# A change to a kernel

A Trainium2 kernel in raw Bass. Each change is traced through the code before it is run; then its result is given, and at the end why.

## The inputs

The reference program's inputs, by name, type and shape:

~~~text
x: float32 [8, 256, 128]
ctx_512: float32 [8, 64, 64]
g_xattn: float32 [1]
g_ffn: float32 [1]
L0_xattn_Wk: float32 [128, 128]
L0_xattn_bk: float32 [128]
L0_xattn_Wq: float32 [128, 128]
L0_xattn_bq: float32 [128]
L0_xattn_Wv: float32 [128, 128]
L0_xattn_bv: float32 [128]
L0_xattn_Wck: float32 [64, 128]
L0_xattn_bck: float32 [128]
L0_xattn_Wcq: float32 [128, 128]
L0_xattn_bcq: float32 [128]
L0_xattn_Wcv: float32 [64, 128]
L0_xattn_bcv: float32 [128]
L0_xattn_Wp: float32 [128, 128]
L0_xattn_bp: float32 [128]
L0_ffn_Wr: float32 [128, 8]
L0_ffn_br: float32 [8]
L0_ffn_ln_g: float32 [128]
L0_ffn_ln_b: float32 [128]
L0_ffn_W1: float32 [8, 128, 512]
L0_ffn_b1: float32 [8, 512]
L0_ffn_W2: float32 [8, 512, 128]
L0_ffn_b2: float32 [8, 128]
~~~

## The kernel

This version passes the check below. Parts that the changes do not touch are left out, as marked.

~~~python
from contextlib import ExitStack
import concourse.bass as bass
from concourse import mybir
ALU = mybir.AluOpType
ACT = mybir.ActivationFunctionType
AX_X = mybir.AxisListType.X
F32 = mybir.dt.float32
BF16 = mybir.dt.bfloat16
I32 = mybir.dt.int32
U32 = mybir.dt.uint32
P = 128
B = 8
T = 256
TC = 64
C = 128
H = 16
D = C // H
NP = H // 2
NT = B * T // P
E = 8
F = 512
FC = F // P
SCALE = float(D) ** -0.5
EPS = 1e-5
NEG = -1e30
R = 2 * D
NS = 2
SHIFT = 3 * R
QROWS, KROWS = 4 * R, 3 * R
QRUNS = [(0, 0, 4 * R), (4 * R, 0, 2 * R), (6 * R, 0, R)]
KRUNS = [(0, 0, 3 * R), (4 * R, R, 2 * R), (6 * R, 2 * R, R)]
XW = 2 * C + 2
DEAD = 1 << 20
RING = 3
VW = 48
NBLK = NT + E - 1
STRIDE = B * T + P
NSLOT = E * STRIDE + P
U = 6
NRT = 16
def build(nc, a, out):
    nchunk = 4
    CT = 4
    with ExitStack() as ctx:
        def sb(name, shape, dt=F32):
            return ctx.enter_context(nc.sbuf_tensor(name, shape, dt))
        def sem(name):
            return ctx.enter_context(nc.semaphore(name))
        def buf(b):
            return int(isinstance(b, int) and b == B - 2)
        def dram(name, shape, dt):
            return nc.dram_tensor(name, shape, dt, kind="Internal").ap()
        ps_all = ctx.enter_context(nc.psum_tensor("ps_all", [P, 8 * 512], F32))
        def pb(i, n=1):
            return ps_all[:, 512 * i:512 * (i + n)]
        q_scr = dram("q_scr", [B, 2, QROWS, NP * T], BF16)
        k_scr = dram("k_scr", [B, KROWS, NP * T], BF16)
        kc_scr = dram("kc_scr", [KROWS, NP * B * TC], BF16)
# ... lines 59 to 64 left out
        K = sb("K", [P, RING, NP, 2, T], BF16)
        K0 = sb("K0", [P, NP * T], BF16)
        QQ = sb("QQ", [P, RING, 2, NP, T], BF16)
# ... lines 68 to 74 left out
        before = sb("before", [P, P], BF16)
# ... lines 76 to 118 left out
        M = sb("M", [P, P])
# ... lines 120 to 135 left out
        rs = sb("rs", [P, 4, 2])
# ... lines 137 to 167 left out
        def part(width, n):
            found = [flat[:, at[0] + width * i:at[0] + width * i + width] for i in range(n)]
            at[0] += width * n
            return found
# ... lines 172 to 212 left out
        s_kcpad = sem("context_keys_padded")
        s_ldq = sem("queries_loaded")
        s_ldk = sem("keys_loaded")
        s_pad = sem("keys_padded")
# ... lines 217 to 245 left out
        s_zr = sem("ffn_rstd_step")
# ... lines 247 to 250 left out
        s_lg = sem("logits_done")
        s_xn = sem("expert_input_done")
        s_rt = sem("routing_step")
        s_ge = sem("gate_exp_done")
        s_rkp = sem("ranks_counted")
        s_slot = sem("slots_done")
        s_sc = [sem("tokens_scattered"), sem("tokens_scattered_b")]
# ... lines 258 to 275 left out
        NLD = 3
        def dead_slots(eng, experts):
            eng.wait_ge(s_slot, 1)
            for e in experts:
                row = eng.value_load(fill_i[0:1, e:e + 1], min_val=0, max_val=E * STRIDE)
                eng.dma_start(xs_scr[bass.ds(row, P)], zrow[:]).then_inc(s_dead, 16)
        @block.sync
        def _(sp):
            for c in range(nchunk):
                sp.dma_start(x_sb[:, CT * c:CT * c + CT, :],
                             a["x"][CT * P * c:CT * P * (c + 1)].rearrange("(t p) c -> p t c", p=P)).then_inc(s_x[c], 16)
                if c == 0:
                    for dst, src in weights:
                        sp.dma_start(dst, src).then_inc(s_w, 16)
            for dst, src in ((w1[:], a["w1"].rearrange("e p f -> p e f")),
                             (w2[:], a["w2"].rearrange("e (k p) c -> p e k c", p=P))):
                sp.dma_start(dst, src).then_inc(s_ew, 16)
            sp.wait_ge(s_zero, 1)
            for ty in range(2):
                sp.dma_start(q_scr[:, ty, SHIFT:QROWS, :].rearrange("b r t -> r b t"),
                             zrows[0:R].unsqueeze(1).to_broadcast([R, B, NP * T])).then_inc(s_init, 16)
            def write_context_keys():
                sp.wait_ge(s_kcp, 4)
                sp.dma_start(kc_scr.rearrange("(i r) (n t) -> (r n) i t", i=3, n=NP), cpiece).then_inc(s_kcw, 16)
            def load_context_keys():
                sp.wait_ge(s_kcw, 16)
                for run in KRUNS:
                    sp.dma_start(Kc0[run[0]:run[0] + run[2]], kc_scr[run[1]:run[1] + run[2]]).then_inc(s_kcl, 16)
            def write_pieces(c):
                for j in range(3):
                    sp.wait_ge(s_p3, 3 * c + j + 1)
                    for bb in range(2):
                        b = 2 * c + bb
                        dst = k_scr[b] if j == 1 else q_scr[b, j // 2, 0:SHIFT]
                        sp.dma_start(dst.rearrange("(i r) (n t) -> (r n) i t", i=3, n=NP),
                                     piece[c % 2][:, j, :, bb * T:(bb + 1) * T]).then_inc(s_pw[c], 16)
            def load(b):
                if not isinstance(b, int) or b >= 1:
                    sp.wait_ge(s_ldq, 16 * NLD * b)
                    sp.sem_inc(s_stand_sp, 1)
                    sp.wait_ge(s_ldk, 16 * NLD * b)
                    sp.sem_inc(s_stand_sp, 1)
                for run in QRUNS:
                    sp.dma_start(QQ[run[0]:run[0] + run[2], bass.ds(b % RING, 1)].rearrange("r o y n t -> r (o y) (n t)"),
                                 q_scr[bass.ds(b, 1), :, run[1]:run[1] + run[2], :]
                                 .rearrange("o y r t -> r (o y) t")).then_inc(s_ldq, 16)
                if not isinstance(b, int) or b >= 1:
                    sp.wait_ge(s_pad, 2 * b)
                    sp.sem_inc(s_stand_sp, 1)
                for run in KRUNS:
                    sp.dma_start(K0[run[0]:run[0] + run[2], :],
                                 k_scr[bass.ds(b, 1), run[1]:run[1] + run[2]].rearrange("o r t -> r (o t)")
                                 ).then_inc(s_ldk, 16)
            def shifts(hf, b, half):
                sp.wait_ge(s_n2, hf + 1)
                sp.sem_inc(s_stand_sp, 1)
                sp.dma_start(m_scr[bass.ds(hf, 1)].rearrange("o i r q -> r (o i) q"), shift[:]).then_inc(s_mw, 16)
                sp.wait_ge(s_mw, 16 * (hf + 1))
                sp.sem_inc(s_stand_sp, 1)
                sp.dma_start(QQ[SHIFT:SHIFT + 2 * NS, bass.ds(b % RING, 1), :, 4 * half:4 * half + 4, :]
                             .rearrange("i o y n t -> i (o y) (n t)"),
                             m_scr[bass.ds(hf, 1)].rearrange("o i (h y r) q -> (o i h) y (r q)", h=2, y=2)
                             ).then_inc(s_mr, 16)
                sp.wait_ge(s_mr, 16 * (hf + 1))
                sp.sem_inc(s_stand_sp, 1)
            write_pieces(0)
            write_context_keys()
            sp.wait_ge(s_init, 32)
            sp.wait_ge(s_zero, 4)
            sp.wait_ge(s_pw[0], 16 * 6)
            load(0)
            write_pieces(1)
            load_context_keys()
            write_pieces(2)
            sp.wait_ge(s_zero, 12)
            load(1)
            write_pieces(3)
            for c in range(1, nchunk):
                sp.wait_ge(s_pw[c], 16 * 6)
            load(2)
            sp.wait_ge(s_io, 4)
            sp.dma_start(xs_scr[E * STRIDE:NSLOT], zrow[:]).then_inc(s_xsz, 16)
            shifts(0, 0, 0)
            shifts(1, 0, 1)
            def body(b, ld, m0, m1):
                if ld:
                    sp.wait_ge(s_stt, 8 * b)
                    sp.sem_inc(s_stand_sp, 1)
                    load(b + 2)
                if m0:
                    shifts(2 * b + 2, b + 1, 0)
                if m1:
                    shifts(2 * b + 3, b + 1, 1)
# ... lines 369 to 375 left out
            def load_block(j, v):
                if not isinstance(j, int) or j >= U:
                    sp.wait_ge(s_yc, 2 * (j - U) + 2)
                    sp.sem_inc(s_stand_sp, 1)
                row = sp.value_load(row_i[0:1, bass.ds(j, 1)], min_val=0, max_val=E * STRIDE)
                sp.dma_start(rx[v], xs_scr[bass.ds(row, P)]).then_inc(s_rx[v], 16)
            sp.wait_ge(s_slot, 2)
            sp.wait_ge(s_sc[0], 32 * (B - 1))
# ... lines 384 to 394 left out
        def _(pool):
# ... lines 396 to 410 left out
            def qq0(i):
                return QQ[:, i].rearrange("p y n t -> p (y n t)").bitcast(F32)
            def rstd_of(c):
                sl = slice(CT * c, CT * c + CT)
                pool.wait_ge(s_st, 3 * (c + 1))
                pool.tensor_tensor(rstd[:, sl], rstd[:, sl], half_neg[:, 0:CT], ALU.pow).then_inc(s_rstd, 1)
# ... lines 417 to 440 left out
                    pool.wait_ge(s_zero, 9)
                    pool.memset(Vcz[64:128, :, :, 24:25], 1.0).then_inc(s_zero, 1)
                    pool.wait_ge(s_zero, 10)
                    pool.memset(qq0(1), 0.0).then_inc(s_zero, 1)
                    pool.memset(qq0(2), 0.0).then_inc(s_zero, 1)
                if c == 1:
                    pool.iota(iota_i[:], pattern=[[1, 32]], base=0, channel_multiplier=0).then_inc(s_io, 1)
                    pool.iota(tok_i[:], pattern=[[P, 2]], base=0, channel_multiplier=1).then_inc(s_io, 1)
                    pool.memset(zrow[:], 0.0).then_inc(s_io, 1)
                    pool.wait_ge(s_io, 3)
                    pool.memset(zrow[:, XW - 1:XW].bitcast(I32), DEAD).then_inc(s_io, 1)
                    pool.iota(region_i[:], pattern=[[STRIDE, E]], base=0, channel_multiplier=0).then_inc(s_io, 1)
                    pool.tensor_copy(iota[:], iota_i[:]).then_inc(s_io, 1)
            def v_blocks(hf, b, half):
                if not isinstance(hf, int) or hf >= 2:
                    pool.wait_ge(s_pv, hf - 1)
                    pool.sem_inc(s_stand_pool, 1)
                pool.tensor_copy(Vz[:, half, :, :, 16:24],
                                 v_all[:, bass.ds(2 * b, 2), 64 * half:64 * half + 64]
                                 .rearrange("p k (h d) -> p k h d", d=D)).then_inc(s_vz, 1)
            def select(b, k):
                pool.wait_ge(s_exp, 8 * b + k + 1)
                pool.sem_inc(s_stand_pool, 1)
                v = probs[:, k, :].rearrange("p (g q) -> p g q", q=256)[:, :, 0:128]
                pool.affine_select(out=v, in_=v, compare_op=ALU.is_ge, fill=0.0, base=0,
                                   pattern=[[0, 4], [1, P]], channel_multiplier=-1).then_inc(s_sel, 1)
            def y_sum(hf, half):
                pool.wait_ge(s_yn, hf + 1)
                if half == 0 and (not isinstance(hf, int) or hf >= 2):
                    pool.wait_ge(s_yt, bass_half(hf))
                pool.tensor_tensor(y_sb[:, :, 64 * half:64 * half + 64], yn[:, 0], yn[:, 1], ALU.add).then_inc(s_y, 1)
            def bass_half(hf):
                return hf // 2
            def ffn_norm(b):
                n0 = 5 * b
                pool.wait_ge(s_zst, 3 * b + 3)
                pool.tensor_tensor(rs[:, 0, :], rs[:, 0, :], half_neg[:, 0:2], ALU.pow).then_inc(s_zr, 1)
                pool.wait_ge(s_zr, n0 + 1)
                pool.tensor_tensor(rs[:, 1, :], mvz[:, :, 1], rs[:, 0, :], ALU.mult).then_inc(s_zr, 1)
                pool.wait_ge(s_zr, n0 + 2)
                pool.tensor_tensor(rs[:, 1, :], rs[:, 1, :], rs[:, 0, :], ALU.mult).then_inc(s_zr, 1)
                pool.wait_ge(s_zr, n0 + 3)
                pool.tensor_tensor(rs[:, 1, :], rs[:, 1, :], eps2[:], ALU.add).then_inc(s_zr, 1)
                pool.wait_ge(s_zr, n0 + 4)
                pool.tensor_tensor(rs[:, 1, :], rs[:, 1, :], half_neg[:, 0:2], ALU.pow).then_inc(s_zr, 1)
            def record(b):
                pool.wait_ge(s_xn, 2 * b + 2)
                pool.sem_inc(s_stand_pool, 1)
                pool.tensor_copy(rcd[:, buf(b), :, C:2 * C], x_sb[:, bass.ds(2 * b, 2), :]).then_inc(s_xc, 1)
            def scatter(b):
                pool.wait_ge(s_xc, b + 1)
                pool.sem_inc(s_stand_pool, 1)
                pool.wait_ge(s_rt, NRT * b + NRT)
                pool.sem_inc(s_stand_pool, 1)
                for t in range(2):
                    pool.indirect_dma_start(out=xs_scr, out_offset=bass.IndirectOffsetOnAxis(
                        ap=slot[:, buf(b), t:t + 1].bitcast(U32), axis=0), in_=rcd[:, buf(b), t, :], in_offset=None
                        ).then_inc(s_sc[buf(b)], 16)
            def body(b, prev3, prev2, prev, cur):
                for k in range(NP):
                    if prev3 and k == 1:
                        record(b - 3)
                    if prev3 and k == 4:
                        scatter(b - 3)
                    if cur:
                        if k == 0:
                            v_blocks(2 * b, b, 0)
                        if k == 4:
                            v_blocks(2 * b + 1, b, 1)
                        select(b, k)
                    if prev and k == 0:
                        y_sum(2 * b - 2, 0)
                    if prev2 and k == 1:
                        ffn_norm(b - 2)
                    if prev:
                        if k == 3:
                            y_sum(2 * b - 1, 1)
                        if k == 4:
                            if not isinstance(b, int) or b >= 2:
                                pool.wait_ge(s_x1, b - 1)
                            pool.sem_inc(s_stand_pool, 1)
                            pool.tensor_tensor(
                                xb[:], x_sb[:, bass.ds(2 * b - 2, 2), :],
                                att_bias[:].unsqueeze(1).to_broadcast([P, 2, C]), ALU.add).then_inc(s_xb, 1)
            pool.wait_ge(s_zero, 10)
            pool.wait_ge(s_v, nchunk)
            pool.wait_ge(s_vc, 2)
            body(0, False, False, False, True)
            pool.wait_ge(s_abias, 1)
            body(1, False, False, True, True)
            body(2, False, True, True, True)
            with pool.Fori(3, B) as b:
                body(b, True, True, True, True)
            body(B, True, True, True, False)
            body(B + 1, True, True, False, False)
            body(B + 2, True, False, False, False)
            def write_out(j, v):
                pool.wait_ge(s_yc, 2 * j + 2)
                pool.sem_inc(s_stand_pool, 1)
                pool.indirect_dma_start(out=out, out_offset=bass.IndirectOffsetOnAxis(
                    ap=yg[v][:, C:C + 1].bitcast(U32), axis=0), in_=yg[v][:, 0:C], in_offset=None,
                    bounds_check=B * T - 1, oob_is_err=False).then_inc(s_yw[v], 16)
# ... lines 543 to 550 left out
        def _(act):
# ... lines 552 to 557 left out
            def xT_copy(c):
                act.wait_ge(s_xTp, c + 1)
                if c >= 2:
                    act.wait_ge(s_pr, 4 * (c - 1))
                act.copy(xT[:, c % 2], pb(5 * (c % 2))).then_inc(s_xT, 1)
# ... lines 563 to 581 left out
            def exp(b, k):
                act.wait_ge(s_stt, 8 * b + k + 1)
                if not isinstance(b, int) or b >= 1:
                    act.wait_ge(s_pv, 2 * b - 1 + k // 4)
                act.activation(probs[:, k, :], pb(2 + 2 * (k % 2), 2), ACT.Exp).then_inc(s_exp, 1)
            def vc_blocks(hf, b, half):
                if not isinstance(hf, int) or hf >= 2:
                    act.wait_ge(s_pv, hf - 1)
                for hh in range(2):
                    pr = slice(64 * hh, 64 * hh + 64)
                    act.copy(
                        Vcz[pr, half, :, 16 * hh:16 * hh + 8],
                        vc_all[pr, bass.ds(b, 1), 64 * half:64 * half + 64]
                        .rearrange("p o (n s d) -> p (o n) s d", s=2, d=D)[:, :, hh, :]).then_inc(s_vcz, 1)
            def shift1(hf):
                act.wait_ge(s_mt, hf + 1)
                if not isinstance(hf, int) or hf >= 1:
                    act.wait_ge(s_mw, 16 * hf)
                act.activation(shift[:, 0, :], pb(7)[0:32, 0:P], ACT.Copy, scale=-1.0).then_inc(s_n1, 1)
            def o_copy(hf):
                act.wait_ge(s_pv, hf + 1)
                if not isinstance(hf, int) or hf >= 1:
                    act.wait_ge(s_ot, hf)
                act.copy(o_sb[:], pb(6)).then_inc(s_osb, 1)
            def yT_copy(b):
                act.wait_ge(s_yt, b + 1)
                act.copy(yT[:], pb(7)[:, 0:T]).then_inc(s_yts, 1)
            def zT_copy(b):
                act.wait_ge(s_zTp, b + 1)
                act.copy(zT[:], pb(7)[:, 0:T]).then_inc(s_zT, 1)
            def body(b, prev2, prev, cur, m):
                for k in range(NP):
                    if cur:
                        if k == 2:
                            vc_blocks(2 * b, b, 0)
                        if k == 6:
                            vc_blocks(2 * b + 1, b, 1)
                        exp(b, k)
                    if prev and k == 1:
                        o_copy(2 * b - 1)
                    if m and k == 1:
                        shift1(2 * b + 2)
                    if prev2 and k == 2:
                        zT_copy(b - 2)
                    if prev2 and k == 6:
                        gate_exp(b - 2)
                    if cur and k == 5:
                        o_copy(2 * b)
                    if m and k == 5:
                        shift1(2 * b + 3)
                    if prev and k == 6:
                        yT_copy(b - 1)
                    if prev2 and k == 7:
                        xn_norm(b - 2)
            def xn_norm(b):
                act.wait_ge(s_zr, 5 * b + 5)
                if isinstance(b, int) and b == B - 1:
                    act.wait_ge(s_sc[0], 32 * (b - 1))
                elif not isinstance(b, int) or 1 <= b < B - 2:
                    act.wait_ge(s_sc[0], 32 * b)
                for i in range(2):
                    act.activation(rcd[:, buf(b), i, 0:C], z[:, i, :],
                                   ACT.Copy, scale=rs[:, 1, i:i + 1]).then_inc(s_xn, 1)
            def gate_exp(b):
                act.wait_ge(s_rt, NRT * b + 2)
                act.activation(work[:], work[:], ACT.Exp).then_inc(s_ge, 1)
# ... lines 648 to 660 left out
            def block_T(j, v):
                act.wait_ge(s_gT, j + 1)
                if not isinstance(j, int) or j >= 2:
                    act.wait_ge(s_h, j - 1)
                act.activation(xnT[v], pb(6 + v)[:, 0:P], ACT.Identity, bias=ln_b, scale=ln_g).then_inc(s_gTc, 1)
            def hidden_T(j, v):
                act.wait_ge(s_hT, j + 1)
                if not isinstance(j, int) or j >= 2:
                    act.wait_ge(s_yp, j - 1)
                act.activation(hidT[v], pb(2 + v), ACT.Relu).then_inc(s_hTc, 1)
            def step(j, n, first, last):
                if not last:
                    block_T(j + 1, (n + 1) % 2)
                if not first:
                    hidden_T(j - 1, (n + 1) % 2)
# ... lines 676 to 685 left out
        def _(dve):
            def pad_keys(b):
                dve.wait_ge(s_ldk, 16 * NLD * (b + 1))
                if not isinstance(b, int) or b >= RING:
                    dve.wait_ge(s_stt, 8 * (b - RING) + 8)
                for h in range(2):
                    dve.tensor_scalar(K[:, bass.ds(b % RING, 1), :, h, :].rearrange("p o n t -> p (o n) t"),
                                       K0[:].rearrange("p (n t) -> p n t", n=NP), own_rows[:, h:h + 1],
                                       one_rows[:, h:h + 1], ALU.mult, ALU.add).then_inc(s_pad, 1)
            def stats(c):
                sl = slice(CT * c, CT * c + CT)
                dve.wait_ge(s_x[c], 16)
                for t in range(CT * c, CT * c + CT):
                    ins = dve.bn_stats(st6[:, t, :], x_sb[:, t, :])
                ins.then_inc(s_st, 1)
                dve.wait_ge(s_st, 3 * c + 1)
                for t in range(CT * c, CT * c + CT):
                    ins = dve.bn_aggr(mv[:, t, :], st6[:, t, :])
                ins.then_inc(s_st, 1)
                dve.wait_ge(s_st, 3 * c + 2)
                dve.tensor_scalar(rstd[:, sl], mv[:, sl, 1], EPS, None, ALU.add).then_inc(s_st, 1)
            def xhat(c):
                dve.wait_ge(s_rstd, c + 1)
                if c >= 2:
                    dve.wait_ge(s_xTp, c - 1)
                for i in range(CT):
                    t = CT * c + i
                    ins = dve.tensor_scalar(xh[:, c % 2, i, :], x_sb[:, t, :], mv[:, t, 0:1], rstd[:, t:t + 1],
                                            ALU.subtract, ALU.mult)
                ins.then_inc(s_xh, 1)
# ... lines 716 to 773 left out
            def reduce(hf, j):
                g = 4 * hf + j
                at = 2 * (g % 3) if isinstance(hf, int) and hf < 3 else 0
                for i in range(2):
                    dve.wait_ge(s_s, 2 * g + i + 1)
                    dve.tensor_reduce(top[:, j, 8 * i:8 * i + 8], pb(at + i).rearrange("p (g k) -> p g k", k=64), AX_X,
                                      ALU.max).then_inc(s_red, 1)
            def maxima(hf):
                Mv = M[:, 0:32].rearrange("p (h y n u) -> p y h n u", y=2, h=2, n=4)
                dve.wait_ge(s_red, 8 * hf + 8)
                if not isinstance(hf, int) or hf >= 1:
                    dve.wait_ge(s_mt, hf)
                dve.tensor_reduce(Mv[:, 0, :, :, 1].rearrange("p h n -> p n h"),
                                  top[:, :, 0:8].rearrange("p n (h g) -> p n h g", h=2), AX_X, ALU.max).then_inc(s_m, 1)
                dve.tensor_reduce(Mv[:, 0, :, :, 0].rearrange("p h n -> p n h"),
                                  top[:, :, 8:12].rearrange("p n (h g) -> p n h g", h=2), AX_X, ALU.max).then_inc(s_m, 1)
                for u in range(2):
                    dve.tensor_copy(Mv[:, 1, :, :, u].rearrange("p h n -> p n h"),
                                    top[:, :, 12 + 2 * u:14 + 2 * u]).then_inc(s_m, 1)
                dve.wait_ge(s_m, 4 * hf + 4)
            def shift2(hf):
                dve.wait_ge(s_n1, hf + 1)
                dve.scalar_tensor_tensor(out=shift[:, 1, :], in0=pb(7)[0:32, 0:P], scalar=-1.0,
                                         in1=shift[:, 0, :], op0=ALU.mult, op1=ALU.subtract).then_inc(s_n2, 1)
            def normalise(hf):
                O = pb(7).rearrange("p (g r) -> p g r", r=16)
                dve.wait_ge(s_ot, hf + 1)
                dve.reciprocal(rec[:], O[:, :, 8]).then_inc(s_rec, 1)
                dve.wait_ge(s_rec, hf + 1)
                if not isinstance(hf, int) or hf >= 1:
                    dve.wait_ge(s_y, hf)
                dve.tensor_tensor(yn[:].rearrange("p y u (g d) -> p (y u g) d", d=D), O[:, :, 0:8],
                                  rec[:].unsqueeze(2).to_broadcast([P, 32, D]), ALU.mult).then_inc(s_yn, 1)
            def x1(b):
                dve.wait_ge(s_att, b + 1)
                dve.wait_ge(s_xb, b + 1)
                dve.tensor_tensor(x_sb[:, bass.ds(2 * b, 2), :], pb(7)[:, 0:2 * C]
                                  .rearrange("p (u c) -> p u c", u=2), xb[:], ALU.add).then_inc(s_x1, 1)
            def ffn_stats(b):
                at = 3 * b
                dve.wait_ge(s_x1, b + 1)
                for i in range(2):
                    ins = dve.bn_stats(st6z[:, i, :], x_sb[:, bass.ds(2 * b + i, 1), :].rearrange("p o c -> p (o c)"))
                ins.then_inc(s_zst, 1)
                dve.wait_ge(s_zst, at + 1)
                dve.sem_inc(s_stand_dve, 1)
                for i in range(2):
                    ins = dve.bn_aggr(mvz[:, i, :], st6z[:, i, :])
                ins.then_inc(s_zst, 1)
                dve.wait_ge(s_zst, at + 2)
                dve.tensor_scalar(rs[:, 0, :], mvz[:, :, 1], EPS, None, ALU.add).then_inc(s_zst, 1)
            def z_norm(b):
                dve.wait_ge(s_zr, 5 * b + 1)
                for i in range(2):
                    dve.tensor_scalar(z[:, i, :], x_sb[:, bass.ds(2 * b + i, 1), :].rearrange("p o c -> p (o c)"),
                                      mvz[:, i, 0:1], rs[:, 0, i:i + 1], ALU.subtract, ALU.mult).then_inc(s_z, 1)
            def logits(b):
                dve.wait_ge(s_lgp, b + 1)
                dve.tensor_tensor(logit[:],
                                  pb(7)[:, 0:2 * E].rearrange("p (t e) -> p t e", t=2),
                                  br_bc.unsqueeze(1).to_broadcast([P, 2, E]), ALU.add).then_inc(s_lg, 1)
            two = lambda v: v.unsqueeze(1).to_broadcast([P, 2, E])
            each = lambda v: v.unsqueeze(2).to_broadcast([P, 2, E])
            def choose(b, n):
                at = NRT * b
                if n == 1:
                    dve.wait_ge(s_lg, b + 1)
                    dve.tensor_reduce(top1[:], logit[:], AX_X, ALU.max).then_inc(s_rt, 1)
                if n == 2:
                    dve.wait_ge(s_rt, at + 1)
                    dve.tensor_tensor(work[:], logit[:], each(top1[:]), ALU.subtract).then_inc(s_rt, 1)
                if n == 3:
                    dve.wait_ge(s_rt, at + 1)
                    dve.tensor_tensor(ties[:], logit[:], each(top1[:]), ALU.is_equal).then_inc(s_rt, 1)
                if n == 4:
                    dve.wait_ge(s_rt, at + 3)
                    dve.tensor_tensor(ties[:], ties[:], two(desc[:]), ALU.mult).then_inc(s_rt, 1)
                if n == 5:
                    dve.wait_ge(s_rt, at + 4)
                    dve.tensor_reduce(last[:], ties[:], AX_X, ALU.max).then_inc(s_rt, 1)
                if n == 6:
                    dve.wait_ge(s_rt, at + 5)
                    dve.tensor_tensor(onehot[:], two(desc[:]), each(last[:]), ALU.is_equal).then_inc(s_rt, 1)
            def place(b, n):
                at = NRT * b
                if n == 7:
                    dve.wait_ge(s_ge, b + 1)
                    dve.tensor_reduce(gate[:], work[:], AX_X, ALU.add).then_inc(s_rt, 1)
                if n == 8:
                    dve.wait_ge(s_rt, at + 7)
                    dve.reciprocal(gate[:], gate[:]).then_inc(s_rt, 1)
                if n == 9:
                    dve.wait_ge(s_rt, at + 8)
                    if isinstance(b, int) and b != B - 2:
                        dve.wait_ge(s_xn, 2 * b + 2)
                    dve.tensor_scalar(rcd[:, buf(b), :, 2 * C], gate[:], tanh_g[:, 1:2], None, ALU.mult).then_inc(s_rt, 1)
                if n == 10:
                    dve.wait_ge(s_rkp, b + 1)
                    dve.tensor_tensor(pos[:], pb(7)[:, P:P + 2 * E].rearrange("p (t e) -> p t e", t=2), two(fill[:]),
                                      ALU.add).then_inc(s_rt, 1)
                if n == 11:
                    dve.wait_ge(s_rt, at + 10)
                    dve.tensor_tensor(fill[:], fill[:], pb(7)[:, P + 2 * E:P + 3 * E], ALU.add).then_inc(s_rt, 1)
                if n == 12:
                    dve.wait_ge(s_rt, at + 10)
                    dve.tensor_tensor(pos[:], pos[:], onehot[:], ALU.mult).then_inc(s_rt, 1)
                if n == 13:
                    dve.wait_ge(s_rt, at + 12)
                    dve.tensor_reduce(slot_f[:], pos[:], AX_X, ALU.add).then_inc(s_rt, 1)
                if n == 14:
                    dve.tensor_copy(rcd[:, buf(b), :, 2 * C + 1].bitcast(I32), tok[:]).then_inc(s_rt, 1)
                if n == 15:
                    dve.wait_ge(s_rt, at + 14)
                    dve.tensor_scalar(tok[:], tok[:], float(T), None, ALU.add).then_inc(s_rt, 1)
                if n == 16:
                    dve.wait_ge(s_rt, at + 13)
                    dve.tensor_copy(slot[:, buf(b)], slot_f[:]).then_inc(s_rt, 1)
            def body(b, prev3, prev2, prev, p1a, p1b):
                for k in range(NP):
                    if prev3:
                        for n in ((7,), (8,), (12,), (13, 14), (15, 16))[k] if k < 5 else ():
                            place(b - 3, n)
                    if (p1a and k < 4) or (p1b and k >= 4):
                        reduce(2 * b + 3 + k // 4, k % 4)
                        if k % 4 == 3:
                            maxima(2 * b + 3 + k // 4)
                    if prev and k == 0:
                        normalise(2 * b - 2)
                    if prev2 and k == 0:
                        ffn_stats(b - 2)
                    if p1a and k == 1:
                        shift2(2 * b + 2)
                    if prev2 and k == 1:
                        z_norm(b - 2)
                    if p1b and k == 2:
                        pad_keys(b + 2)
                    if prev and k == 3:
                        normalise(2 * b - 1)
                    if prev2 and k == 4:
                        logits(b - 2)
                    if p1a and k == 5:
                        shift2(2 * b + 3)
                    if prev and k == 7:
                        x1(b - 1)
                    if prev3 and k == 1:
                        for n in (9, 10, 11):
                            place(b - 3, n)
                    if prev2:
                        for n in ((1,), (2, 3), (4,), (5, 6))[k - 4] if k >= 4 else ():
                            choose(b - 2, n)
            dve.wait_ge(s_io, 6)
            dve.tensor_scalar(desc[:], iota[:, 0:E], -1.0, float(E), ALU.mult, ALU.add).then_inc(s_pre, 1)
            dve.tensor_copy(tok[:], tok_i[:]).then_inc(s_pre, 1)
            dve.tensor_copy(region[:], region_i[:]).then_inc(s_pre, 1)
            dve.tensor_copy(fill[:], region_i[:]).then_inc(s_pre, 1)
            dve.tensor_scalar(iota_p[:], iota[:], float(P), None, ALU.mult).then_inc(s_pre, 1)
            dve.wait_ge(s_pre, 5)
            for hf in range(3):
                for j in range(4):
                    reduce(hf, j)
                    if hf and j == 2:
                        shift2(hf - 1)
                maxima(hf)
            body(0, False, False, False, True, True)
            body(1, False, False, True, True, True)
            body(2, False, True, True, True, True)
            with dve.Fori(3, 6) as b:
                body(b, True, True, True, True, True)
            body(6, True, True, True, True, False)
            body(7, True, True, True, False, False)
            body(8, True, True, True, False, False)
            body(9, True, True, False, False, False)
            body(10, True, False, False, False, False)
            step = [NRT * B]
            def did(ins):
                step[0] += 1
                ins.then_inc(s_rt, 1)
                dve.wait_ge(s_rt, step[0])
            dve.tensor_copy(fill_i[:], fill[:]).then_inc(s_slot, 1)
            did(dve.tensor_tensor(count[:], fill[:], region[:], ALU.subtract))
            did(dve.tensor_tensor(over[:], count[:].unsqueeze(2).to_broadcast([P, E, NT]),
                                  iota_p[:, 0:NT].unsqueeze(1).to_broadcast([P, E, NT]), ALU.is_gt))
            did(dve.tensor_reduce(nblk[:], over[:], AX_X, ALU.add))
# ... lines 957 to 973 left out
            def bias1(j, n):
                e = dve.value_load(owner[0:1, bass.ds(j, 1)], min_val=0, max_val=E - 1)
                dve.wait_ge(s_h, j + 1)
                if not isinstance(j, int) or j >= 2:
                    dve.wait_ge(s_hT, j - 1)
                dve.tensor_tensor(hid[n % 2], pb(n % 2), b1_bc[:, bass.ds(e, 1), :].rearrange("p o f -> p (o f)"),
                                  ALU.add).then_inc(s_hc, 1)
            def bias2(j, v, turn):
                e = dve.value_load(owner[0:1, bass.ds(j, 1)], min_val=0, max_val=E - 1)
                dve.wait_ge(s_yp, j + 1)
                dve.tensor_tensor(yb[v % 2], pb(4 + v % 2)[:, 0:C], b2_bc[:, bass.ds(e, 1), :]
                                  .rearrange("p o f -> p (o f)"), ALU.add).then_inc(s_yb, 1)
                if not isinstance(turn, int) or turn >= 1:
                    dve.wait_ge(s_yw[v], 16 * turn)
                dve.tensor_copy(yg[v][:, C:C + 1].bitcast(I32), rx[v][:, XW - 1:XW].bitcast(I32)).then_inc(s_yc, 1)
                dve.wait_ge(s_yb, j + 1)
                dve.scalar_tensor_tensor(out=yg[v][:, 0:C], in0=yb[v % 2], scalar=rx[v][:, 2 * C:2 * C + 1],
                                         in1=rx[v][:, C:2 * C], op0=ALU.mult, op1=ALU.add).then_inc(s_yc, 1)
# ... lines 992 to 1009 left out
        def _(pe):
# ... lines 1011 to 1015 left out
            def transposes(c):
                pe.wait_ge(s_xh, c + 1)
                if c >= 2:
                    pe.wait_ge(s_xT, c - 1)
                for i in range(CT):
                    ins = pe.transpose(pb(5 * (c % 2))[:, P * i:P * i + P], xh[:, c % 2, i, :], ident[:])
                ins.then_inc(s_xTp, 1)
            def context_values(i, bank):
                for j in range(4):
                    ins = pe.matmul(pb(bank)[:, C * j:C * j + C],
                                    ctxT2[:, 4 * i + j].rearrange("p u t -> p (u t)"), w_cv, start=True, stop=True)
                ins.then_inc(s_vcps, 1)
# ... lines 1028 to 1052 left out
            def pass1(hf, b, half, j):
# ... lines 1054 to 1056 left out
                at = 2 * (g % 3) if ahead == 3 else 0
                slot = bass.ds(b % RING, 1)
                k2 = K[:, slot, hp].rearrange("p o h t -> p (o h) t")
                q2 = QQ[:, slot, 0, hp].rearrange("p o t -> p (o t)")
                qc2 = QQ[:, slot, 1, hp].rearrange("p o t -> p (o t)")
                kc2 = Kc[:, bass.ds(hp * B + b, 1)].rearrange("p o h t -> p (o h t)")
                mask = causal[:].unsqueeze(1).to_broadcast([P, 2, P])
                b0, b1 = pb(at), pb(at + 1)
                if ahead == 1 or g >= ahead:
                    pe.wait_ge(s_red, 2 * (g - ahead) + 1)
                pe.matmul(b0, q2[:, P:T], k2, start=True, stop=True)
                pe.matmul(b0.rearrange("p (h t) -> p h t", h=2)[:, :, P:T], ident_bf[:], mask, start=False, stop=True,
                          skip_group_check=True).then_inc(s_s, 1)
                if ahead == 1 or g >= ahead:
                    pe.wait_ge(s_red, 2 * (g - ahead) + 2)
                pe.matmul(b1[:, 0:256], q2[:, 0:P], k2[:, :, 0:P], start=True, stop=False)
# ... lines 1073 to 1075 left out
            def pass2(b, k):
                g = 8 * b + k
                if not isinstance(b, int) or g >= 2:
                    pe.wait_ge(s_exp, g - 1)
                else:
                    pe.wait_ge(s_red, 2 * (10 + g) + 2)
                if k % 4 == 0:
                    pe.wait_ge(s_mr, 16 * (2 * b + k // 4 + 1))
                slot = bass.ds(b % RING, 1)
                k2 = K[:, slot, k].rearrange("p o h t -> p (o h) t")
                q2 = QQ[:, slot, 0, k].rearrange("p o t -> p (o t)")
                qc2 = QQ[:, slot, 1, k].rearrange("p o t -> p (o t)")
                b0, b1 = pb(2 + 2 * (k % 2)), pb(3 + 2 * (k % 2))
                for hh in range(2):
                    pe.matmul(b0[:, T * hh:T * hh + T], k2[:, hh, 0:P], q2, start=True, stop=True)
                    pe.matmul(b1[:, T * hh:T * hh + P], k2[:, hh, P:T], q2[:, P:T], start=True, stop=True)
                pe.matmul(b1.rearrange("p (g q) -> p g q", q=256)[:, :, P:256], Kc[:, bass.ds(k * B + b, 1)].rearrange("p o h t -> p (o h t)"),
                          qc2.rearrange("p (g q) -> p g q", q=P), start=True, stop=True).then_inc(s_stt, 1)
            def pv(hf, half):
                pe.wait_ge(s_sel, 4 * hf + 4)
                pe.wait_ge(s_vz, hf + 1)
                pe.wait_ge(s_vcz, 2 * hf + 2)
                if not isinstance(hf, int) or hf >= 1:
                    pe.wait_ge(s_osb, hf)
                O = pb(6)
# ... lines 1101 to 1119 left out
            def max_T(hf):
                pe.wait_ge(s_m, 4 * hf + 4)
                pe.transpose(pb(7)[:, 0:P], M[:], ident[:]).then_inc(s_mt, 1)
            def o_T(hf):
                pe.wait_ge(s_osb, hf + 1)
                for i in range(4):
                    ins = pe.transpose(pb(7)[:, P * i:P * i + P], o_sb[:, P * i:P * i + P], ident[:])
                ins.then_inc(s_ot, 1)
            def y_T(b):
                pe.wait_ge(s_y, 2 * b + 2)
                for i in range(2):
                    ins = pe.transpose(pb(7)[:, P * i:P * i + P], y_sb[:, i, :], ident[:])
                ins.then_inc(s_yt, 1)
            def project(b):
                pe.wait_ge(s_yts, b + 1)
                for i in range(2):
                    ins = pe.matmul(pb(7)[:, C * i:C * i + C], yT[:, P * i:P * i + P], w_p, start=True, stop=True)
                ins.then_inc(s_att, 1)
            def z_T(b):
                pe.wait_ge(s_z, 2 * b + 2)
                for i in range(2):
                    ins = pe.transpose(pb(7)[:, P * i:P * i + P], z[:, i, :], ident[:])
                ins.then_inc(s_zTp, 1)
            def route(b):
                pe.wait_ge(s_zT, b + 1)
                for i in range(2):
                    ins = pe.matmul(pb(7)[:, E * i:E * i + E], zT[:, P * i:P * i + P], w_r, start=True, stop=True)
                ins.then_inc(s_lgp, 1)
            def counts(b):
                pe.wait_ge(s_rt, NRT * b + 6)
                prefix, total = pb(7)[:, P:P + 2 * E], pb(7)[:, P + 2 * E:P + 3 * E]
                pe.matmul(prefix[:, 0:E], before[:], onehot[:, 0, :], start=True, stop=True)
                pe.matmul(prefix[:, E:2 * E], before[:], onehot[:, 1, :], start=True, stop=False)
                pe.matmul(prefix[:, E:2 * E], ones_bf[:], onehot[:, 0, :], start=False, stop=True)
                pe.matmul(total, ones_bf[:], onehot[:, 0, :], start=True, stop=False)
                pe.matmul(total, ones_bf[:], onehot[:, 1, :], start=False, stop=True).then_inc(s_rkp, 1)
            def body(b, prev3, prev2, prev, cur, p1a, p1b):
                for k in range(NP):
                    if cur:
                        pass2(b, k)
                    if p1a and k < 4:
                        pass1(2 * b + 3, b + 1, 1, k)
                    if p1b and k >= 4:
                        if k == 4:
                            pe.wait_ge(s_ldq, 16 * NLD * (b + 3))
                            pe.wait_ge(s_pad, 2 * (b + 3))
                        pass1(2 * b + 4, b + 2, 0, k - 4)
                    if prev and k == 0:
                        if prev2:
                            pe.wait_ge(s_x1, b - 1)
                        o_T(2 * b - 2)
                    if prev and k == 1:
                        pv(2 * b - 1, 1)
                    if prev and k == 1:
                        pe.wait_ge(s_yn, 2 * b - 1)
                    if prev3 and k == 1:
                        if not prev2:
                            pe.wait_ge(s_lg, b - 2)
                        counts(b - 3)
                    if p1a and k == 1:
                        max_T(2 * b + 2)
                    if prev3 and k == 2:
                        pe.wait_ge(s_rt, NRT * (b - 3) + 11)
                    if prev2 and k == 2:
                        if p1a:
                            pe.wait_ge(s_n2, 2 * b + 3)
                        elif prev:
# ... lines 1187 to 1190 left out
                    if prev and k == 3:
                        if prev2:
                            pe.wait_ge(s_zT, b - 1)
                        elif p1a:
                            pe.wait_ge(s_n2, 2 * b + 3)
                        o_T(2 * b - 1)
                    if prev2 and k == 4:
                        if prev:
                            pe.wait_ge(s_yn, 2 * b)
                        route(b - 2)
                    if cur and k == 5:
                        pv(2 * b, 0)
                    if p1a and k == 5:
                        if prev2:
                            pe.wait_ge(s_lg, b - 1)
                        elif prev:
# ... lines 1207 to 1210 left out
                    if prev and k == 6:
                        if p1a:
                            pe.wait_ge(s_n2, 2 * b + 4)
                        else:
# ... lines 1215 to 1223 left out
            for hf in range(3):
                if hf % 2 == 0:
                    pe.wait_ge(s_ldq, 16 * NLD * (hf // 2 + 1))
                    pe.wait_ge(s_pad, 2 * (hf // 2 + 1))
                for j in range(4):
# ... lines 1229 to 1244 left out
            def block_T(j, v, turn):
                pe.wait_ge(s_rx[v], 16 * (turn + 1))
                if not isinstance(j, int) or j >= 2:
                    pe.wait_ge(s_gTc, j - 1)
                pe.transpose(pb(6 + v % 2)[:, 0:P], rx[v][:, 0:C], ident[:]).then_inc(s_gT, 1)
            def expert(j):
                return pe.value_load(owner[0:1, bass.ds(j, 1)], min_val=0, max_val=E - 1)
            def hidden(j, n, e):
                pe.wait_ge(s_gTc, j + 1)
                if not isinstance(j, int) or j >= 2:
                    pe.wait_ge(s_hc, j - 1)
                pe.matmul(pb(n % 2), xnT[n % 2], w1[:, bass.ds(e, 1), :].rearrange("p o f -> p (o f)"),
                          start=True, stop=True).then_inc(s_h, 1)
            def hidden_T(j, v):
                pe.wait_ge(s_hc, j + 1)
                if not isinstance(j, int) or j >= 2:
                    pe.wait_ge(s_hTc, j - 1)
                for k in range(FC):
                    ins = pe.transpose(pb(2 + v)[:, P * k:P * k + P], hid[v][:, P * k:P * k + P], ident[:])
                ins.then_inc(s_hT, 1)
            def outp(j, v, e):
                pe.wait_ge(s_hTc, j + 1)
                if not isinstance(j, int) or j >= 2:
                    pe.wait_ge(s_yb, j - 1)
                for k in range(FC):
                    ins = pe.matmul(pb(4 + v)[:, 0:C], hidT[v][:, P * k:P * k + P],
                                    w2[:, bass.ds(e, 1), k, :].rearrange("p o c -> p (o c)"),
                                    start=(k == 0), stop=(k == FC - 1))
                ins.then_inc(s_yp, 1)
            def step(j, n, turn, e):
# ... lines 1275 to 1277 left out
                hidden(j, n, e[n])
                if not isinstance(j, int) or j < NBLK - 1:
                    block_T(j + 1, (n + 1) % U, turn + (n + 1) // U)
                if not isinstance(j, int) or j >= 1:
                    hidden_T(j - 1, (n + 1) % 2)
                if n < U - 1 and not (isinstance(j, int) and j == NBLK - 1):
                    e[n + 1] = expert(j + 1)
                if not isinstance(j, int) or j >= 2:
                    outp(j - 2, n % 2, e[n - 2] if n >= 2 else expert(j - 2))
            pe.wait_ge(s_ew, 32)
# ... lines 1288 to 1300 left out
def _by_row(w):
    return w.reshape(-1, NP, 2, D).transpose(0, 3, 2, 1).reshape(-1, C)
def kernel(**inputs):
    import numpy as np
    import concourse.bacc as bacc
    from concourse.bass_utils import run_bass_kernel_spmd as run
    inp = {k: np.ascontiguousarray(v) for k, v in inputs.items()}
    att = lambda n: inp["L0_xattn_" + n]
# ... lines 1309 to 1327 left out
    aps = {k: nc.dram_tensor("in_" + k, v.shape, mybir.dt.from_np(v.dtype), kind="ExternalInput").ap()
           for k, v in arrays.items()}
    out = nc.dram_tensor("out", [B * T, C], F32, kind="ExternalOutput").ap()
    build(nc, aps, out)
    r = run(nc, [{"in_" + k: v for k, v in arrays.items()}], core_ids=[0])
    return r.results[0]["out"].reshape(B, T, C)
~~~

## The check

Each version is built for the chip and then run in the instruction-level simulator with its race detector on. The run must end, and the outputs must be finite and agree with the reference within bounds. A version can fail by a data race, a semaphore race, a deadlock, NaN or inf, wrong values, a read of memory that it has not written, or a refusal by the build. The simulator fills memory that was never written with NaN and refuses most reads of bytes that still belong to an earlier tile.

## Change 1, to the kernel above

~~~diff
--- before.py
+++ after.py
@@ -315,10 +315,6 @@
                     sp.sem_inc(s_stand_sp, 1)
                     sp.wait_ge(s_ldk, 16 * NLD * b)
                     sp.sem_inc(s_stand_sp, 1)
-                for run in QRUNS:
-                    sp.dma_start(QQ[run[0]:run[0] + run[2], bass.ds(b % RING, 1)].rearrange("r o y n t -> r (o y) (n t)"),
-                                 q_scr[bass.ds(b, 1), :, run[1]:run[1] + run[2], :]
-                                 .rearrange("o y r t -> r (o y) t")).then_inc(s_ldq, 16)
                 if not isinstance(b, int) or b >= 1:
                     sp.wait_ge(s_pad, 2 * b)
                     sp.sem_inc(s_stand_sp, 1)
@@ -326,6 +322,10 @@
                     sp.dma_start(K0[run[0]:run[0] + run[2], :],
                                  k_scr[bass.ds(b, 1), run[1]:run[1] + run[2]].rearrange("o r t -> r (o t)")
                                  ).then_inc(s_ldk, 16)
+                for run in QRUNS:
+                    sp.dma_start(QQ[run[0]:run[0] + run[2], bass.ds(b % RING, 1)].rearrange("r o y n t -> r (o y) (n t)"),
+                                 q_scr[bass.ds(b, 1), :, run[1]:run[1] + run[2], :]
+                                 .rearrange("o y r t -> r (o y) t")).then_inc(s_ldq, 16)
             def shifts(hf, b, half):
                 sp.wait_ge(s_n2, hf + 1)
                 sp.sem_inc(s_stand_sp, 1)
@@ -498,7 +498,7 @@
                         ).then_inc(s_sc[buf(b)], 16)
             def body(b, prev3, prev2, prev, cur):
                 for k in range(NP):
-                    if prev3 and k == 1:
+                    if prev3 and k == 2:
                         record(b - 3)
                     if prev3 and k == 4:
                         scatter(b - 3)
@@ -824,6 +824,8 @@
                 dve.tensor_scalar(rs[:, 0, :], mvz[:, :, 1], EPS, None, ALU.add).then_inc(s_zst, 1)
             def z_norm(b):
                 dve.wait_ge(s_zr, 5 * b + 1)
+                if not isinstance(b, int) or b >= 1:
+                    dve.wait_ge(s_xn, 2 * b)
                 for i in range(2):
                     dve.tensor_scalar(z[:, i, :], x_sb[:, bass.ds(2 * b + i, 1), :].rearrange("p o c -> p (o c)"),
                                       mvz[:, i, 0:1], rs[:, 0, i:i + 1], ALU.subtract, ALU.mult).then_inc(s_z, 1)
@@ -895,8 +897,6 @@
                             place(b - 3, n)
                     if (p1a and k < 4) or (p1b and k >= 4):
                         reduce(2 * b + 3 + k // 4, k % 4)
-                        if k % 4 == 3:
-                            maxima(2 * b + 3 + k // 4)
                     if prev and k == 0:
                         normalise(2 * b - 2)
                     if prev2 and k == 0:
@@ -915,6 +915,8 @@
                         shift2(2 * b + 3)
                     if prev and k == 7:
                         x1(b - 1)
+                    if (p1a and k == 3) or (p1b and k == 7):
+                        maxima(2 * b + 3 + k // 4)
                     if prev3 and k == 1:
                         for n in (9, 10, 11):
                             place(b - 3, n)
~~~

### Trace

1. The diff, in order.
 - `load(b)` (SP): the three `QRUNS` DMAs (q_scr to QQ, s_ldq) now follow the `s_pad` wait and the `KRUNS` DMAs (k_scr to K0, s_ldk).
 - Pool `body`: `record(b - 3)` (waits s_xn, reads x_sb, writes rcd, raises s_xc) moves from k == 1 to k == 2.
 - `z_norm` (DVE): new wait `s_xn >= 2*b` for b >= 1, before z is written.
 - DVE `body`: `maxima` (top to M, s_m) moves from just after `reduce` to after `x1` in the same k.

2. Load order. Could QQ now arrive too late for someone whom the s_pad wait needs? Load(b+2) waits s_pad 2(b+2), raised by `pad_keys(b+1)` in DVE body(b-1) at k == 2. That needs s_ldk from load(b+1) and s_stt 8(b-2), nothing from QQ of b+2. PE asks for QQ of b+2 at `pe.wait_ge(s_ldq, 16 * NLD * (b + 3))`, k == 4 of body(b). No cycle. For load(2), s_pad 4 needs pad_keys(1), whose call is in left-out lines; PE already needs s_pad 4 for hf = 2, before any use of QQ(2). Slot (b+2)%3 is guarded by s_stt 8b as before, and K0 by the same s_pad wait.

3. z_norm, as a possible deadlock. In DVE body(b), z_norm(b-2) waits s_xn 2(b-2), i.e. xn_norm(b-3), at k == 7 of ACT body(b-1). That needs s_zr 5(b-3)+5 and s_sc[0] 32(b-3), thus scatter(b-4) at k == 4 of Pool body(b-1), which needs s_rt of place(b-4), in DVE body(b-1) by k == 4. All lie before DVE body(b) k == 1. Last trip: z_norm(7) waits s_xn 14 from xn_norm(6), which has no s_sc wait. It ends.

4. maxima. Normalise(2b-1) at k == 3 needs o_T(2b-1) at PE k == 3; max_T(2b+3) comes only at PE k == 5. x1(b-1) at k == 7 needs project(b-1), and the printed k == 6 gate is s_n2 2b+4 from shift2(2b+3), fed by maxima(2b+3). max_T(2b+4) belongs to PE body(b+1). `top` is next overwritten by the reduce at k == 4 or of the next body, after maxima, which ends with DVE's own wait for `s_m` 4*hf + 4 and so covers its reads. Sound on the printed lines.

5. record. Its own data: scatter at k == 4 still follows, and s_xc counts are unchanged. But which later Pool work used its wait `s_xn, 2 * b + 2`? At k == 1 `ffn_norm(b - 2)` formerly followed record(b-3). ffn_norm writes `rs[:, 1, :]`; `xn_norm(b-3)` on ACT reads `scale=rs[:, 1, i:i + 1]`. Now ffn_norm(b-2) runs without that wait.

6. Is the write-after-read closed otherwise? Trips b = 3 to 7: select(b,0) and select(b,1) precede ffn_norm on Pool and wait s_exp 8b+1 and 8b+2. Those exps are issued after xn_norm(b-3) of ACT body(b-1), and the Trainium skill states ScalarE's queue is strict FIFO; a completed exp(b,1) therefore covers xn_norm. Closed there.

7. Trip b = 8: `body(B, True, True, True, False)` has no select. Pool's last s_exp wait is 64, exp(7,7), which ACT issues before xn_norm(5) within k == 7. Pool k == 0 is y_sum(14,0): s_yn 15 comes from normalise(14), o_T(14), s_osb 15, that is o_copy(14) at ACT body(7) k == 5, earlier still. ffn_norm(6) waits s_zst 21 from ffn_stats(6); DVE passes place(5,7) on s_ge 6 (ACT k == 6) and x1(6), which comes through yT_copy(6) at k == 6. z_norm(5) waited only s_xn 10. xn_norm(5) itself may stand on s_sc[0] 160, the scatter(4) DMAs. Nothing printed orders it before the write.

8. Trip b = 9: ffn_norm(7) waits s_zst 24; its chain is x1(7), project, yT_copy(7) at ACT body(8) k == 6. xn_norm(6) follows at k == 7. DVE has waited s_xn 12 only (z_norm(6), place(5,9)); z_norm(7), with 14, comes after ffn_stats(7) at k == 0, and Pool does not wait for it. Open as well.

9. PE body lines 1187-1190, 1207-1210 and 1215-1223 are left out; the printed chain shows no s_xn there, and the verdict rests on what is printed.

10. Weighing: the load, z_norm and maxima moves hold. The record move takes away the only printed ordering of ffn_norm's write to rs[:,1] behind xn_norm's read in the two drain trips. The race detector should report rs, Pool against ACT, first at b = 8. Wrong values would need an unlucky schedule, so the race is the forecast.

Verdict before the run: it fails with a data race (chance of passing: 7 in 100).

### Result

The version failed with a data race.

~~~text
RaceCondition: Single-core race (core 0)
WRITE(rs) without proper synchronization with prior op READ(rs) which is Activation instruction #190, but this WRITE is only synchronized with Activation instructions through #189.
Prior Instruction I-1595 : ACT Activation wait:S[tokens_scattered]>=160 out=[dt.float32@rcd_set:[[1032, 128], [1, 128]]] in=[dt.float32@z_set:[[256, 128], [1, 128]], 0, dt.float32@rs_set+2:[[8, 128], [1, 1]], 0] func=ActivationFunctionType.Copy  update:S[expert_input_done]++1
Current Instruction I-1057 :  PL TensorTensor wait:S[ffn_rstd_step]>=31 out=[dt.float32@rs_set+2:[[8, 128], [1, 2]]] in=[dt.float32@mvz_set+1:[[4, 128], [2, 2]], dt.float32@rs_set:[[8, 128], [1, 2]]] op=AluOpType.mult  update:S[ffn_rstd_step]++1
~~~

## Trying a fix

Step 7 already found it: `xn_norm(5)` is the read, Activation instruction #190 waiting for 160, and `ffn_norm(6)` is the write, with s_ring count 31 being `s_zr` at n0 + 1. The repair owes `ffn_norm` its own `s_xn` wait, which also closes step 8.

~~~diff
--- before.py
+++ after.py
@@ -474,4 +474,6 @@
             def ffn_norm(b):
                 n0 = 5 * b
+                if not isinstance(b, int) or b >= 1:
+                    pool.wait_ge(s_xn, 2 * b)
                 pool.wait_ge(s_zst, 3 * b + 3)
                 pool.tensor_tensor(rs[:, 0, :], rs[:, 0, :], half_neg[:, 0:2], ALU.pow).then_inc(s_zr, 1)
~~~

`ffn_norm(b)` now waits for both increments of `xn_norm(b - 1)`, the count that `record(b - 1)` gave it at k == 1 before the change, so no new cycle arises. Both increments come from ACT in order. Between the old and new places of `record` stand only `select` and `ffn_norm`. What remains is a fault hidden in trips 9 and 10 or behind left-out PE lines; the run got as far as trip 8, which makes that unlikely. Chance of passing: 92 in 100.

The patched version passed the check.

The pass confirms that `ffn_norm` lacked a wait behind `xn_norm`; the patched version was not run on a chip. The patch cures the fault and keeps all of the change. The wait could also stand after `pool.wait_ge(s_zr, n0 + 1)`, since only `rs[:, 1, :]` needs it; placed earlier, it holds the pow on `rs[:, 0, :]` too. "s_ring count 31" names no semaphore: the 31 is the wait on `s_zr`.

## Why change 1 failed

The deciding rule comes from the code and the message: a write needs a wait that covers the completion of another engine's earlier read of the same bytes. Before the change, `pool.wait_ge(s_xn, 2 * b + 2)` in `record(b - 3)` stood ahead of `ffn_norm(b - 2)` on Pool and gave that cover in every trip that needed it.

A chip can be harmed: engines synchronise only through semaphores, as the Trainium skill states, and `xn_norm(5)` may stand on the scatter DMAs while Pool overwrites its scale. Wrong values were not shown by a run.

The trace in hindsight. Steps 5 to 7 decided it: the lost `s_xn` wait, then trip b = 8.

Step 2 is false in one count: "s_stt 8(b-2)". `pad_keys(b+1)` waits 8(b+1-RING)+8 = 8(b-1). Its conclusion stands.

Step 8's pair, `ffn_norm(7)` against `xn_norm(6)`, was not shown by a run, because the message reports only the first; the patched version closes it with `s_xn` 14. Step 4's places for `max_T(2b+3)` and `project(b-1)` rest on left-out PE lines. The patched version keeps the load, `z_norm` and `maxima` parts and passes, which bears out the conclusions of steps 2 to 4 for the simulator only.

To carry over. When a block that contains a wait moves later on its queue, list the reads and writes that ran behind that wait and, for each that relied on it, find another wait that orders it, trying the drain trips separately, where a switched-off branch may remove the substitute.
